# Re-dealing the max-tile, value-matmul and max-transpose schedule of the cross-attention windows

A Trainium2 kernel in raw Bass, reviewed for correctness before it was run.

## The reference

~~~python
import numpy as np
import jax
import jax.numpy as jnp
def _softmax(x, axis=-1):
    return jax.nn.softmax(x, axis=axis)
def _gelu(x):
    return jax.nn.gelu(x, approximate=True)
def _silu(x):
    return jax.nn.silu(x)
def _sigmoid(x):
    return jax.nn.sigmoid(x)
def _layernorm(x, axis=-1, eps=1e-05):
    m = jnp.mean(x, axis=axis, keepdims=True)
    v = jnp.var(x, axis=axis, keepdims=True)
    return (x - m) / jnp.sqrt(v + eps)
def _scatter_add(tgt, idx, src, axis=0):
    return tgt.at[idx].add(src)
def _segment_sum(src, seg, n):
    return jax.ops.segment_sum(src, seg, n)
kernel_name = 'mk_xattn_seq_d2_seqx_r8_91249a'
def setup_inputs(seed: int=0):
    np.random.seed(seed)
    _w = jnp.asarray
    def _rec_inputs():
        import jax
        import jax.numpy as jnp
        _rk = jax.random.key(seed)
        x = -0.0005207 + 1.001 * jax.random.normal(jax.random.fold_in(_rk, 1), (8, 56, 128), jnp.float32)
        _lenS = 56 - jax.random.randint(jax.random.fold_in(_rk, 7), (8,), 0, max(1, 56 // 4) + 1, jnp.int32)
        _lenS2 = 1500 - jax.random.randint(jax.random.fold_in(_rk, 8), (8,), 0, max(1, 1500 // 4) + 1, jnp.int32)
        _ctx_1024P = jax.random.normal(jax.random.fold_in(_rk, 11), (8, 16, 128), jnp.float32)
        _ctx_1024c = jax.random.dirichlet(jax.random.fold_in(_rk, 511), 0.3 * jnp.ones((16,), jnp.float32), (8, 1500))
        _ctx_1024t = jnp.einsum('bsk,bkd->bsd', _ctx_1024c, _ctx_1024P)
        _ctx_1024t = _ctx_1024t * jax.lax.rsqrt(jnp.mean(jnp.square(_ctx_1024t)) + 1e-12) * 0.953939
        ctx_1024 = 4.13588e-05 + 0.999923 * (_ctx_1024t + 0.3 * jax.random.normal(jax.random.fold_in(_rk, 611), (8, 1500, 128), jnp.float32))
        return (x, ctx_1024)
    x, ctx_1024 = _rec_inputs()
    def _L0_xattn_setup():
        import jax, jax.numpy as jnp
        import numpy as np
        D, H, E, K, DFF = (128, 16, 8, 2, 512)
        B, L, T = (4, 64, 256)
        EPS = 1e-05
        def _xavier(key, shape):
            fan_in, fan_out = (shape[-1], shape[-2])
            a = jnp.sqrt(6.0 / (fan_in + fan_out))
            return jax.random.uniform(key, shape, jnp.float32, -a, a)
        def _ln(x, g, b):
            m = x.mean(-1, keepdims=True)
            v = ((x - m) ** 2).mean(-1, keepdims=True)
            return (x - m) / jnp.sqrt(v + EPS) * g + b
        def _mha(q_in, kv_in, in_w, in_b, out_w, out_b):
            wq, wk, wv = jnp.split(in_w, 3, axis=0)
            bq, bk, bv = jnp.split(in_b, 3, axis=0)
            dh = D // H
            def heads(x, w, b):
                y = x @ w.T + b
                return y.reshape(x.shape[0], x.shape[1], H, dh).transpose(0, 2, 1, 3)
            q = heads(q_in, wq, bq)
            k = heads(kv_in, wk, bk)
            v = heads(kv_in, wv, bv)
            scores = jnp.einsum('bhqd,bhkd->bhqk', q, k) / jnp.sqrt(jnp.float32(dh))
            attn = jax.nn.softmax(scores, axis=-1)
            out = jnp.einsum('bhqk,bhkd->bhqd', attn, v)
            out = out.transpose(0, 2, 1, 3).reshape(q_in.shape[0], q_in.shape[1], D)
            return out @ out_w.T + out_b
        def _fuse_moe(x, ln_g, ln_b, rw, rb, fc1_w, fc1_b, fc2_w, fc2_b):
            h = _ln(x, ln_g, ln_b)
            logits = h @ rw.T + rb
            vals, idx = jax.lax.top_k(logits, K)
            gates = jax.nn.softmax(vals, axis=-1)
            N = x.shape[0] * x.shape[1]
            hf = h.reshape(N, D)
            h1 = jax.nn.gelu(jnp.einsum('nd,efd->enf', hf, fc1_w) + fc1_b[:, None, :], approximate=False)
            eo = jnp.einsum('enf,edf->end', h1, fc2_w) + fc2_b[:, None, :]
            idx_f = idx.reshape(N, K)
            gates_f = gates.reshape(N, K)
            gathered = eo[idx_f, jnp.arange(N)[:, None], :]
            mixed = (gathered * gates_f[..., None]).sum(axis=1).reshape(x.shape)
            return x + mixed
        key = jax.random.key(seed)
        ks = jax.random.split(key, 16)
        inp = {'latents': jax.random.normal(ks[0], (B, L, D), jnp.float32), 'tokens': jax.random.normal(ks[1], (B, T, D), jnp.float32), 'sa_ln_g': jnp.ones((D,)), 'sa_ln_b': jnp.zeros((D,)), 'sa_in_w': _xavier(ks[2], (3 * D, D)), 'sa_in_b': jnp.zeros((3 * D,)), 'sa_out_w': _xavier(ks[3], (D, D)), 'sa_out_b': jnp.zeros((D,)), 'ca_q_ln_g': jnp.ones((D,)), 'ca_q_ln_b': jnp.zeros((D,)), 'ca_kv_ln_g': jnp.ones((D,)), 'ca_kv_ln_b': jnp.zeros((D,)), 'ca_in_w': _xavier(ks[4], (3 * D, D)), 'ca_in_b': jnp.zeros((3 * D,)), 'ca_out_w': _xavier(ks[5], (D, D)), 'ca_out_b': jnp.zeros((D,)), 'moe_ln_g': jnp.ones((D,)), 'moe_ln_b': jnp.zeros((D,)), 'router_w': _xavier(ks[6], (E, D)), 'router_b': jnp.zeros((E,)), 'e_fc1_w': jax.vmap(lambda k: _xavier(k, (DFF, D)))(jax.random.split(ks[7], E)), 'e_fc1_b': jnp.zeros((E, DFF)), 'e_fc2_w': jax.vmap(lambda k: _xavier(k, (D, DFF)))(jax.random.split(ks[8], E)), 'e_fc2_b': jnp.zeros((E, D))}
        return inp
    _L0_xattn_all = _L0_xattn_setup()
    _L0_xattn_in = {k: v for k, v in _L0_xattn_all.items() if k in ('sa_ln_g', 'sa_ln_b', 'sa_in_w', 'sa_in_b', 'sa_out_w', 'sa_out_b', 'ca_q_ln_g', 'ca_q_ln_b', 'ca_kv_ln_g', 'ca_kv_ln_b', 'ca_in_w', 'ca_in_b', 'ca_out_w', 'ca_out_b', 'moe_ln_g', 'moe_ln_b', 'router_w', 'router_b', 'e_fc1_w', 'e_fc1_b', 'e_fc2_w', 'e_fc2_b')}
    del _L0_xattn_all
    def _L1_xattn_setup():
        import jax, jax.numpy as jnp
        import numpy as np
        D_MODEL = 128
        NUM_HEADS = 16
        HEAD_DIM = D_MODEL // NUM_HEADS
        SCALE = HEAD_DIM ** (-0.5)
        LN_EPS = 1e-05
        Q_EPS = 1e-05
        def bit_quant(W):
            gamma = jnp.mean(jnp.abs(W))
            Wq = jnp.clip(jnp.round(W / (gamma + Q_EPS)), -1.0, 1.0) * gamma
            return W + jax.lax.stop_gradient(Wq - W)
        def layer_norm(x, gamma, beta):
            mu = jnp.mean(x, axis=-1, keepdims=True)
            var = jnp.mean(jnp.square(x - mu), axis=-1, keepdims=True)
            return (x - mu) * jax.lax.rsqrt(var + LN_EPS) * gamma + beta
        key = jax.random.key(seed)
        ks = jax.random.split(key, 8)
        B, T, T_ctx, C = (4, 128, 256, D_MODEL)
        w_std = C ** (-0.5)
        return {'x': jax.random.normal(ks[0], (B, T, C), jnp.float32), 'context': jax.random.normal(ks[1], (B, T_ctx, C), jnp.float32), 'Wq': jax.random.normal(ks[2], (C, C), jnp.float32) * w_std, 'bq': jnp.zeros((C,), jnp.float32), 'Wk': jax.random.normal(ks[3], (C, C), jnp.float32) * w_std, 'bk': jnp.zeros((C,), jnp.float32), 'Wv': jax.random.normal(ks[4], (C, C), jnp.float32) * w_std, 'bv': jnp.zeros((C,), jnp.float32), 'Wo': jax.random.normal(ks[5], (C, C), jnp.float32) * w_std, 'bo': jnp.zeros((C,), jnp.float32), 'ln_gamma': jnp.ones((C,), jnp.float32), 'ln_beta': jnp.zeros((C,), jnp.float32)}
    _L1_xattn_all = _L1_xattn_setup()
    _L1_xattn_in = {k: v for k, v in _L1_xattn_all.items() if k in ('Wq', 'bq', 'Wk', 'bk', 'Wv', 'bv', 'Wo', 'bo', 'ln_gamma', 'ln_beta')}
    del _L1_xattn_all
    return {'x': x, 'ctx_1024': ctx_1024, 'L0_xattn_sa_ln_g': _L0_xattn_in['sa_ln_g'], 'L0_xattn_sa_ln_b': _L0_xattn_in['sa_ln_b'], 'L0_xattn_sa_in_w': _L0_xattn_in['sa_in_w'], 'L0_xattn_sa_in_b': _L0_xattn_in['sa_in_b'], 'L0_xattn_sa_out_w': _L0_xattn_in['sa_out_w'], 'L0_xattn_sa_out_b': _L0_xattn_in['sa_out_b'], 'L0_xattn_ca_q_ln_g': _L0_xattn_in['ca_q_ln_g'], 'L0_xattn_ca_q_ln_b': _L0_xattn_in['ca_q_ln_b'], 'L0_xattn_ca_kv_ln_g': _L0_xattn_in['ca_kv_ln_g'], 'L0_xattn_ca_kv_ln_b': _L0_xattn_in['ca_kv_ln_b'], 'L0_xattn_ca_in_w': _L0_xattn_in['ca_in_w'], 'L0_xattn_ca_in_b': _L0_xattn_in['ca_in_b'], 'L0_xattn_ca_out_w': _L0_xattn_in['ca_out_w'], 'L0_xattn_ca_out_b': _L0_xattn_in['ca_out_b'], 'L0_xattn_moe_ln_g': _L0_xattn_in['moe_ln_g'], 'L0_xattn_moe_ln_b': _L0_xattn_in['moe_ln_b'], 'L0_xattn_router_w': _L0_xattn_in['router_w'], 'L0_xattn_router_b': _L0_xattn_in['router_b'], 'L0_xattn_e_fc1_w': _L0_xattn_in['e_fc1_w'], 'L0_xattn_e_fc1_b': _L0_xattn_in['e_fc1_b'], 'L0_xattn_e_fc2_w': _L0_xattn_in['e_fc2_w'], 'L0_xattn_e_fc2_b': _L0_xattn_in['e_fc2_b'], 'L1_xattn_Wq': _L1_xattn_in['Wq'], 'L1_xattn_bq': _L1_xattn_in['bq'], 'L1_xattn_Wk': _L1_xattn_in['Wk'], 'L1_xattn_bk': _L1_xattn_in['bk'], 'L1_xattn_Wv': _L1_xattn_in['Wv'], 'L1_xattn_bv': _L1_xattn_in['bv'], 'L1_xattn_Wo': _L1_xattn_in['Wo'], 'L1_xattn_bo': _L1_xattn_in['bo'], 'L1_xattn_ln_gamma': _L1_xattn_in['ln_gamma'], 'L1_xattn_ln_beta': _L1_xattn_in['ln_beta']}
def reference(x, ctx_1024, L0_xattn_sa_ln_g, L0_xattn_sa_ln_b, L0_xattn_sa_in_w, L0_xattn_sa_in_b, L0_xattn_sa_out_w, L0_xattn_sa_out_b, L0_xattn_ca_q_ln_g, L0_xattn_ca_q_ln_b, L0_xattn_ca_kv_ln_g, L0_xattn_ca_kv_ln_b, L0_xattn_ca_in_w, L0_xattn_ca_in_b, L0_xattn_ca_out_w, L0_xattn_ca_out_b, L0_xattn_moe_ln_g, L0_xattn_moe_ln_b, L0_xattn_router_w, L0_xattn_router_b, L0_xattn_e_fc1_w, L0_xattn_e_fc1_b, L0_xattn_e_fc2_w, L0_xattn_e_fc2_b, L1_xattn_Wq, L1_xattn_bq, L1_xattn_Wk, L1_xattn_bk, L1_xattn_Wv, L1_xattn_bv, L1_xattn_Wo, L1_xattn_bo, L1_xattn_ln_gamma, L1_xattn_ln_beta):
    import jax
    import jax.numpy as jnp
    def _L0_xattn_ref(latents, tokens, sa_ln_g, sa_ln_b, sa_in_w, sa_in_b, sa_out_w, sa_out_b, ca_q_ln_g, ca_q_ln_b, ca_kv_ln_g, ca_kv_ln_b, ca_in_w, ca_in_b, ca_out_w, ca_out_b, moe_ln_g, moe_ln_b, router_w, router_b, e_fc1_w, e_fc1_b, e_fc2_w, e_fc2_b):
        import jax, jax.numpy as jnp
        import numpy as np
        D, H, E, K, DFF = (128, 16, 8, 2, 512)
        B, L, T = (4, 64, 256)
        EPS = 1e-05
        def _xavier(key, shape):
            fan_in, fan_out = (shape[-1], shape[-2])
            a = jnp.sqrt(6.0 / (fan_in + fan_out))
            return jax.random.uniform(key, shape, jnp.float32, -a, a)
        def _ln(x, g, b):
            m = x.mean(-1, keepdims=True)
            v = ((x - m) ** 2).mean(-1, keepdims=True)
            return (x - m) / jnp.sqrt(v + EPS) * g + b
        def _mha(q_in, kv_in, in_w, in_b, out_w, out_b):
            wq, wk, wv = jnp.split(in_w, 3, axis=0)
            bq, bk, bv = jnp.split(in_b, 3, axis=0)
            dh = D // H
            def heads(x, w, b):
                y = x @ w.T + b
                return y.reshape(x.shape[0], x.shape[1], H, dh).transpose(0, 2, 1, 3)
            q = heads(q_in, wq, bq)
            k = heads(kv_in, wk, bk)
            v = heads(kv_in, wv, bv)
            scores = jnp.einsum('bhqd,bhkd->bhqk', q, k) / jnp.sqrt(jnp.float32(dh))
            attn = jax.nn.softmax(scores, axis=-1)
            out = jnp.einsum('bhqk,bhkd->bhqd', attn, v)
            out = out.transpose(0, 2, 1, 3).reshape(q_in.shape[0], q_in.shape[1], D)
            return out @ out_w.T + out_b
        def _fuse_moe(x, ln_g, ln_b, rw, rb, fc1_w, fc1_b, fc2_w, fc2_b):
            h = _ln(x, ln_g, ln_b)
            logits = h @ rw.T + rb
            vals, idx = jax.lax.top_k(logits, K)
            gates = jax.nn.softmax(vals, axis=-1)
            N = x.shape[0] * x.shape[1]
            hf = h.reshape(N, D)
            h1 = jax.nn.gelu(jnp.einsum('nd,efd->enf', hf, fc1_w) + fc1_b[:, None, :], approximate=False)
            eo = jnp.einsum('enf,edf->end', h1, fc2_w) + fc2_b[:, None, :]
            idx_f = idx.reshape(N, K)
            gates_f = gates.reshape(N, K)
            gathered = eo[idx_f, jnp.arange(N)[:, None], :]
            mixed = (gathered * gates_f[..., None]).sum(axis=1).reshape(x.shape)
            return x + mixed
        q = _ln(latents, sa_ln_g, sa_ln_b)
        x = latents + _mha(q, q, sa_in_w, sa_in_b, sa_out_w, sa_out_b)
        qc = _ln(x, ca_q_ln_g, ca_q_ln_b)
        kv = _ln(tokens, ca_kv_ln_g, ca_kv_ln_b)
        x = x + _mha(qc, kv, ca_in_w, ca_in_b, ca_out_w, ca_out_b)
        return _fuse_moe(x, moe_ln_g, moe_ln_b, router_w, router_b, e_fc1_w, e_fc1_b, e_fc2_w, e_fc2_b)
    def _L1_xattn_ref(x, context, Wq, bq, Wk, bk, Wv, bv, Wo, bo, ln_gamma, ln_beta):
        import jax, jax.numpy as jnp
        import numpy as np
        D_MODEL = 128
        NUM_HEADS = 16
        HEAD_DIM = D_MODEL // NUM_HEADS
        SCALE = HEAD_DIM ** (-0.5)
        LN_EPS = 1e-05
        Q_EPS = 1e-05
        def bit_quant(W):
            gamma = jnp.mean(jnp.abs(W))
            Wq = jnp.clip(jnp.round(W / (gamma + Q_EPS)), -1.0, 1.0) * gamma
            return W + jax.lax.stop_gradient(Wq - W)
        def layer_norm(x, gamma, beta):
            mu = jnp.mean(x, axis=-1, keepdims=True)
            var = jnp.mean(jnp.square(x - mu), axis=-1, keepdims=True)
            return (x - mu) * jax.lax.rsqrt(var + LN_EPS) * gamma + beta
        B, T, C = x.shape
        T_ctx = context.shape[1]
        residual = x
        xn = layer_norm(x, ln_gamma, ln_beta)
        q = xn @ bit_quant(Wq).T + bq
        k = context @ bit_quant(Wk).T + bk
        v = context @ bit_quant(Wv).T + bv
        q = q.reshape(B, T, NUM_HEADS, HEAD_DIM)
        k = k.reshape(B, T_ctx, NUM_HEADS, HEAD_DIM)
        v = v.reshape(B, T_ctx, NUM_HEADS, HEAD_DIM)
        scores = jnp.einsum('bqhd,bkhd->bhqk', q, k) * SCALE
        probs = jax.nn.softmax(scores, axis=-1)
        out = jnp.einsum('bhqk,bkhd->bqhd', probs, v).reshape(B, T, C)
        return residual + (out @ bit_quant(Wo).T + bo)
    x = _L0_xattn_ref(x, ctx_1024, L0_xattn_sa_ln_g, L0_xattn_sa_ln_b, L0_xattn_sa_in_w, L0_xattn_sa_in_b, L0_xattn_sa_out_w, L0_xattn_sa_out_b, L0_xattn_ca_q_ln_g, L0_xattn_ca_q_ln_b, L0_xattn_ca_kv_ln_g, L0_xattn_ca_kv_ln_b, L0_xattn_ca_in_w, L0_xattn_ca_in_b, L0_xattn_ca_out_w, L0_xattn_ca_out_b, L0_xattn_moe_ln_g, L0_xattn_moe_ln_b, L0_xattn_router_w, L0_xattn_router_b, L0_xattn_e_fc1_w, L0_xattn_e_fc1_b, L0_xattn_e_fc2_w, L0_xattn_e_fc2_b)
    x = _L1_xattn_ref(x, ctx_1024, L1_xattn_Wq, L1_xattn_bq, L1_xattn_Wk, L1_xattn_bk, L1_xattn_Wv, L1_xattn_bv, L1_xattn_Wo, L1_xattn_bo, L1_xattn_ln_gamma, L1_xattn_ln_beta)
    return x
_drawn_inputs = setup_inputs
def setup_inputs(seed=0):
    import zlib
    import numpy as np
    out = dict(_drawn_inputs(seed))
    spreads = {'L0_xattn_sa_ln_g': (1.0, 0.2),
     'L0_xattn_sa_ln_b': (0.0, 0.1),
     'L0_xattn_sa_in_b': (0.0, 0.1),
     'L0_xattn_sa_out_b': (0.0, 0.1),
     'L0_xattn_ca_q_ln_g': (1.0, 0.2),
     'L0_xattn_ca_q_ln_b': (0.0, 0.381),
     'L0_xattn_ca_kv_ln_g': (1.0, 0.2),
     'L0_xattn_ca_kv_ln_b': (0.0, 0.1),
     'L0_xattn_ca_in_b': (0.0, 0.1),
     'L0_xattn_ca_out_b': (0.0, 0.1),
     'L0_xattn_moe_ln_g': (1.0, 0.2),
     'L0_xattn_moe_ln_b': (0.0, 0.1),
     'L0_xattn_router_b': (0.0, 0.1),
     'L0_xattn_e_fc1_b': (0.0, 0.1),
     'L0_xattn_e_fc2_b': (0.0, 0.1),
     'L1_xattn_bq': (0.0, 0.8),
     'L1_xattn_bk': (0.0, 0.8),
     'L1_xattn_bv': (0.0, 0.1),
     'L1_xattn_bo': (0.0, 0.1),
     'L1_xattn_ln_gamma': (1.0, 0.6),
     'L1_xattn_ln_beta': (0.0, 0.8)}
    factors = {}
    for name, (base, spread) in spreads.items():
        noise = np.random.default_rng([zlib.crc32(name.encode()), seed]).standard_normal(out[name].shape)
        drawn = base * np.exp(spread * noise) if base else spread * noise
        out[name] = jnp.asarray(drawn.astype(out[name].dtype))
    for name, factor in factors.items():
        out[name] = (out[name] * factor).astype(out[name].dtype)
    return out
~~~

## The kernel before

This version passed the check below.

Parts that the change does not touch are left out, as marked.

~~~python
from contextlib import ExitStack
import numpy as np
import concourse.bass as bass
from concourse import mybir
ALU = mybir.AluOpType
ACT = mybir.ActivationFunctionType
AX = mybir.AxisListType
F32 = mybir.dt.float32
BF16 = mybir.dt.bfloat16
B, L, D, T = 8, 56, 128, 1500
H, DH = 16, 8
E, DFF = 8, 512
EPS = 1e-5
N = B * L
TT, TP = 4, 112
PAIRS = H // 2
PR = 2 * DH
K_PART = (0, 0, 0, 1, 1, 2)
Q_PART = (0, 1, 2, 0, 1, 0)
TERMS = len(K_PART)
SROWS = TERMS * PR
MROWS = 2
KROWS = SROWS + MROWS
PC = 2 * L
KC = 125
NCH = T // KC
STEPS = NCH
HSTEP = STEPS // 2
TPAD = KC * (NCH - 1) + 128
THIRD = T // 3
CPT = NCH // 3
VW = 9
VCOLS = 160
SCALE = float(DH) ** -0.5
TILES = PAIRS * 3
CPE = DFF // D
FC1_AHEAD = 2
CHUNKS = E * CPE
HT, HN = TT // 2, N // 2
PTB = 4
WB = 3
N_LN = 5
RB0, TRI0 = 3 * D, 3 * D + E
K_STEP, V_STEP, BACK_STEP, FORTH_STEP, CTX_STEP = 0, 4, 7, 11, STEPS - 3
Q2_STEP, Q1_STEP = 1, 10
START_TILES = 18
def spread_tiles(own, per):
    tiles = [(0, j) for j in range(TILES - own, TILES)] + [(1, j) for j in range(TILES)]
    assert sum(per) == len(tiles)
    return [tiles[sum(per[:k]):sum(per[:k + 1])] for k in range(STEPS)]
STEP_TILES = spread_tiles(0, (3, 3, 3, 2, 2, 2, 2, 2, 1, 1, 2, 1))
OWN_MX_STEP, NEXT_MX_STEP = 1, 6
FIRST_TILES = spread_tiles(TILES - START_TILES, (3, 3, 3, 3, 2, 2, 3, 3, 2, 2, 2, 2))
FIRST_OWN_MX_STEP, FIRST_NEXT_MX_STEP = 3, 8
OUT_AT, LN_AT, ROUTER_AT, GATES_AT, B2_AT = (5, 10), (6, 10), (6, 11), (7, 9), (7, 11)
LN5_AT, Q2_AT = (0, 10), (1, 10)
SPLIT2_AT = ((1, 11), (2, 0), (2, 1))
TERNARY_AT = ((4, 5), (4, 6), (4, 7), (4, 9), (4, 10), (4, 11), (5, 4), (5, 5), (5, 6), (5, 7), (5, 9))
TAIL_BACK, TAIL_FORTH, TAIL_OUT, TAIL_LN, TAIL_ROUTER, TAIL_GATES, TAIL_B2 = 1, 3, 5, 9, 11, 18, 20
TAIL_EXP, V0_PLACE = 15, 10
V0_LN, V0_Q, V0_MAX = 4, 6, 21
V0_TILES = {i: ((2 * (i - 13), 2 * (i - 13) + 1) if i < 19 else (i - 7,)) for i in range(13, CHUNKS - 1)}
SA_STEPS = B + 4
SA_PIECES = {1: (("t", 0, 0), ("t", 0, 1)), 2: (("t", 0, 2),), 3: (("k", 0, 0),), 4: (("k", 0, 1),),
             5: (("k", 0, 2),), 7: (("t", 1, 0),), 8: (("t", 1, 1),), 9: (("t", 1, 2),)}
class Unit:
    def __init__(self, s, it, c):
        self.s, self.it, self.c = s, it, c
        self.par = c % 2
        self.u = c if it is None else it * 2 + c
    def __add__(self, d):
        return Unit(self.s, self.it, self.c + d)
    def exists(self):
        return 0 <= self.c < B
    def later(self, d):
        g = B * self.s + self.c + d
        return Unit(g // B, None, g % B) if g < 2 * B else None
    def first(self):
        return self.s == 0 and self.c == 0
    def tiles(self, k):
        if not (self + 1).exists():
            return []
        return FIRST_TILES[k] if self.first() else STEP_TILES[k]
    def mx_steps(self):
        return (FIRST_OWN_MX_STEP, FIRST_NEXT_MX_STEP) if self.first() else (OWN_MX_STEP, NEXT_MX_STEP)
    def count(self, per, off):
        base = (B * self.s + self.c) * per + off
        return base if self.it is None else self.it * (2 * per) + base
    def pass_par_count(self, per, off):
        base = self.c // 2 * per + off
        return base if self.it is None else self.it * per + base
    def par_count(self, per, off):
        base = (B // 2 * self.s + self.c // 2) * per + off
        return base if self.it is None else self.it * per + base
def wait(eng, sem, value):
    if not isinstance(value, int) or value > 0:
        eng.wait_ge(sem, value)
def run_windows(s, window):
    for u in range(B):
        window(Unit(s, None, u))
OUT_PARTS = (range(TT), range(0, HT), range(HT, TT), range(0, HT), range(HT, HT + 1), range(HT + 1, TT))
OUT_LAYER = (0, 1, 1, 2, 2, 2)
OUT_MISC = (1, 3, 4)
def token_tiles(n):
    return range(TT) if n < 2 else range(HT * (n % 2), HT * (n % 2 + 1))
def build_kernel(nc, x_in, ctx_in, ctxT_in, watt_in, vec_in, rows_in, rwT_in, w1T_in, w2T_in, b2_in,
                 ident_in, mask_in, out):
    with ExitStack() as ctx:
        def sb(name, shape, dt=F32):
            return ctx.enter_context(nc.sbuf_tensor(name, shape, dt))
        def sem(name):
            return ctx.enter_context(nc.semaphore(name))
        ST = ctx.enter_context(nc.psum_tensor("ST", [128, 2, 2, 512], F32))
        SM = ctx.enter_context(nc.psum_tensor("SM", [128, 2, 512], F32))
        PO = ctx.enter_context(nc.psum_tensor("PO", [128, 512], F32))
        MI = ctx.enter_context(nc.psum_tensor("MI", [128, 512], F32))
        MX = [ST[0:MROWS * 4, k % 2, 0, 4 * PC:4 * PC + L].bitcast(BF16) for k in (NEXT_MX_STEP, OWN_MX_STEP)]
        MX_APART = MI[0:MROWS * 4, 0:L].bitcast(BF16)
        OT = ST[:, FORTH_STEP % 2, 1, 4 * PC:4 * PC + L]
        ident = sb("ident", [128, 128])
        identb = sb("identb", [128, 128], BF16)
        vec = sb("vec", [128, 3 * WB + 2 * N_LN + E * CPE])
# ... lines 123 to 155 left out
        PT = pts[:].rearrange("p (b c n) -> p b c n", b=PTB, c=2)
# ... lines 157 to 190 left out
        K_BANKS = (ST[:, 0, 0], ST[:, 0, 1], MI)
# ... lines 192 to 205 left out
        X_LN = (LN_SA, LN_CAQ, LN_MOE, LN_MOE, LN_L1, LN_L1)
# ... lines 207 to 253 left out
        def _(sp):
# ... lines 255 to 258 left out
            def load_ctx(n):
                if n.it is not None or n.c >= 2:
                    sp.wait_ge(xt_full, (n + -2).count(3, 3))
                src = ctx_in[bass.ds(n.u, 1)].rearrange("a (p c) d -> (a p) c d", c=NCH)
# ... lines 263 to 281 left out
            def load_qall(n):
                cols = slice(0, N) if n == 0 else slice(HN * (n - 1), HN * n)
                for part, ready in enumerate((q1_ready, q2_ready, q3_ready)):
                    sp.wait_ge(ready, n + 1)
# ... lines 286 to 294 left out
            def restack(n, half):
                split = n.count(3, 3)
                if n.s or n.it is not None or n.c >= 2:
                    sp.wait_ge(st_full, (n + -2).count(STEPS, HSTEP * (half + 1)))
                sp.wait_ge(k3_done, split)
                for t in range(TERMS):
# ... lines 301 to 303 left out
            def place(n, half):
                if n.s == 0 and n.c == 1:
                    sp.wait_ge(qall_loaded, 16 * TERMS)
                if n.s == 1 and n.c in (1, B // 2):
                    sp.wait_ge(qall_loaded, 16 * TERMS * (2 + n.c // (B // 2)))
                if n.s or n.c >= 2:
                    sp.wait_ge(st_full, (n + -2).count(STEPS, HSTEP * (half + 1)))
                pairs = slice(4 * half, 4 * half + 4)
                for hh in range(2):
# ... lines 313 to 315 left out
            def window(n):
                nxt, k_unit, xT_unit = n.later(1), n.later(2), n.later(3)
                if (n + 1).exists() and not (n.s == 1 and n.c == 0):
                    place(n + 1, 1)
                    restack(n + 1, 1)
                if n.s == 0 and n.c == B - 1:
                    restack(nxt, 1)
                if n.s == 1 and n.c == 2:
                    load_qall(2)
                if n.s == 0 and (n + 4).exists():
                    load_ctx(n + 4)
                if (n + 2).exists():
                    place(n + 2, 0)
                if k_unit is not None:
                    restack(k_unit, 0)
                if xT_unit is not None and xT_unit.s == 1:
                    load_xT(xT_unit)
                if n.s == 0 and n.c in (3, 4):
# ... lines 334 to 347 left out
            restack(v0 + 1, 1)
            sp.wait_ge(pv_done, Unit(0, None, B - 1).count(STEPS, STEPS))
            for e in range(5, E):
                load_expert(e)
# ... lines 352 to 467 left out
        def _(act):
# ... lines 469 to 493 left out
            def evac_v(n, i):
                act.wait_ge(vp_full, n.count(3, i + 1))
                if i == 0:
                    if n.s == 0 and n.c < 2:
                        act.wait_ge(v_ones, 2)
                    else:
                        act.wait_ge(pv_done, (n + -2).count(STEPS, STEPS))
                dst = vaug[n.par][:, CPT * i:CPT * (i + 1), 0:H * VW].rearrange(
                    "k b (h c) -> k b h c", c=VW)[:, :, :, 0:DH]
# ... lines 503 to 516 left out
            def exp_step(n, k):
                act.wait_ge(st_full, n.count(STEPS, k + 1))
                wait(act, pv_done, n.count(STEPS, k + 1 - PTB))
                nc.scalar.activation(PT[:, k % PTB], ST[:, k % 2, :, 0:4 * PC], ACT.Exp, scale=SCALE
                                     ).then_inc(exp_done, 1)
            def evac_po(n):
                act.wait_ge(pv_done, n.count(STEPS, STEPS))
                nc.scalar.activation(po[:], PO[:, 0:2 * PC], ACT.Copy).then_inc(po_evac, 1)
            def evac_on(n, bank=OT):
# ... lines 526 to 551 left out
            def start_pass():
# ... lines 553 to 557 left out
                shift(first, 0)
                evac_xT(first + 2, (2,))
            act.wait_ge(ld_x, 32)
            nc.scalar.activation(identb[:], ident[:], ACT.Copy).then_inc(identb_ready, 1)
# ... lines 562 to 566 left out
            def evac_piece(kind, unit, third):
                n = Unit(0, None, unit)
                if kind == "t":
                    evac_xT(n, (third,))
                else:
                    evac_k(n, third)
            for i in range(SA_STEPS):
# ... lines 574 to 589 left out
                if 0 <= i - 2 < B:
# ... lines 591 to 593 left out
                    nc.scalar.activation(po[:], PO[:, 0:2 * PC], ACT.Copy).then_inc(sa_po, 1)
                if len(pieces) > 1:
                    evac_piece(*pieces[1])
            for i in range(3):
# ... lines 598 to 624 left out
        def _(dve):
            def token_stats(n):
                if n == 0:
                    dve.wait_ge(ld_x, 32)
                elif n >= 4:
                    dve.wait_ge(expert_added, E * (n - 3))
                else:
                    dve.wait_ge(x_added, n)
                ts = token_tiles(n)
# ... lines 634 to 649 left out
            def token_gain(n):
# ... lines 651 to 653 left out
                cols = slice(TP * token_tiles(n)[0], TP * (token_tiles(n)[-1] + 1))
                src = SM[:, 0, 0:N] if n < 2 else MI[:, 0:HN]
                nc.vector.tensor_scalar(hT[:, cols], src, ln_vec(X_LN[n], 0), ln_vec(X_LN[n], 1),
                                        ALU.mult, ALU.add).then_inc(hT_ready, 1)
            def split_q(n, parts=range(3)):
                c = slice(0, N) if n == 0 else slice(HN * (n - 1), HN * n)
                src, layer = (SM[:, 0, 0:N], 1) if n == 0 else (MI[:, 0:HN], 2)
                if 0 in parts:
                    dve.wait_ge(qp_full, n + 1)
# ... lines 663 to 700 left out
            def reduce_tile(n, j, banks=2):
                dve.wait_ge(sm_full, n.count(TILES, j + 1))
                nc.vector.tensor_reduce(mxp[:, j // 3, j % 3:j % 3 + 1], tile_bank(j, banks), AX.X,
                                        ALU.max).then_inc(sm_red, 1)
            def max_parts(n, half):
                dve.wait_ge(sm_red, n.count(TILES, TILES // 2 * (half + 1)))
                nc.vector.tensor_reduce(nmx[:], mxp[:, 4 * half:4 * half + 4], AX.X, ALU.max, negate=True
                                        ).then_inc(nmx_ready, 1)
                wait(dve, mx_full, n.count(2, half))
# ... lines 710 to 713 left out
            def place_q(n, half):
# ... lines 715 to 717 left out
                if n.s:
                    dve.wait_ge(st_full, (n + -2).count(STEPS, HSTEP * (half + 1)))
                pairs = slice(4 * half, 4 * half + 4)
                for hh in range(2):
# ... lines 722 to 724 left out
                last.then_inc(qst_ready, 1)
            def normalise(back, full, rden_sem, done, full_at, rden_at, par):
                dve.wait_ge(full, full_at)
                heads = back[0:L, 0:H * VW].rearrange("q (h x) -> q h x", x=VW)
                nc.vector.reciprocal(rden[:], heads[:, :, DH]).then_inc(rden_sem, 1)
                dve.wait_ge(rden_sem, rden_at)
                nc.vector.tensor_tensor(on[:, par], heads[:, :, 0:DH],
                                        rden[:].unsqueeze(2).broadcast_to([L, H, DH]), ALU.mult).then_inc(done, 1)
            def normalise_unit(n):
                normalise(MI, pot_full, rden_ready, norm_done, n.count(1, 1), n.count(1, 1), n.par)
            def add_projection(n):
                dve.wait_ge(op_full, n + 1)
                ts = OUT_PARTS[n]
                t = slice(ts[0], ts[-1] + 1)
                bank = MI if n in OUT_MISC else PO
                nc.vector.tensor_tensor(xt[:, t], xt[:, t],
                                        bank[0:TP, 0:D * len(ts)].rearrange("p (t d) -> p t d", d=D),
                                        ALU.add).then_inc(x_added, 1)
            def router_ranks(h):
# ... lines 744 to 755 left out
                nc.vector.tensor_tensor(cmp[:, 1, t], other, mine, ALU.is_equal)
                nc.vector.tensor_reduce(top[:, 0, t], lg[:, t], AX.X, ALU.max).then_inc(cmp_ready, 1)
                dve.wait_ge(cmp_ready, 3 * h + 1)
                eq = cmp[:, 1, t].rearrange("p t e f -> p t (e f)")
# ... lines 760 to 789 left out
            def add_expert(h, e):
                dve.wait_ge(fc2_step, CHUNKS * h + CPE * (e + 1))
                if e == 0:
                    dve.wait_ge(gates_ready, h + 1)
                    dve.wait_ge(b2_added, h + 1)
                wait(dve, expert_added, E * h + e)
                for t in range(HT):
                    tile = HT * h + t
                    last = nc.vector.scalar_tensor_tensor(
                        out=xt[:, tile], in0=ST[0:TP, 1, e % 2, D * t:D * (t + 1)], scalar=gates[:, tile, e:e + 1],
                        in1=xt[:, tile], op0=ALU.mult, op1=ALU.add)
                last.then_inc(expert_added, 1)
            def ternary_weights(m):
                if m == 0:
                    dve.wait_ge(gam_ready, 1)
                    nc.vector.tensor_scalar(thr[:, 0], gam[:], EPS, 0.5, ALU.add, ALU.mult)
                    nc.vector.tensor_scalar(thr[:, 1], gam[:], EPS, -0.5, ALU.add, ALU.mult).then_inc(thr_ready, 1)
                if 1 <= m <= 4:
                    w = m - 1
                    dve.wait_ge(thr_ready, 1)
                    nc.vector.tensor_scalar(wt[:, 0, w], watt[:, 2, w], thr[:, 0, w:w + 1], None, ALU.is_gt)
                    nc.vector.tensor_scalar(wt[:, 1, w], watt[:, 2, w], thr[:, 1, w:w + 1], None, ALU.is_lt
                                            ).then_inc(tern1, 1)
                if m == 5:
                    dve.wait_ge(tern1, 4)
                    nc.vector.tensor_tensor(wt[:, 0], wt[:, 0], wt[:, 1], ALU.subtract).then_inc(tern2, 1)
                if 6 <= m <= 9:
                    w = m - 6
                    dve.wait_ge(tern2, 1)
                    nc.vector.scalar_tensor_tensor(out=wt[:, 1, w], in0=wt[:, 0, w], scalar=gam[:, w:w + 1],
                                                   in1=watt[:, 2, w], op0=ALU.mult, op1=ALU.subtract).then_inc(tern3, 1)
                if m == 10:
                    dve.wait_ge(tern3, 4)
                    nc.vector.tensor_tensor(watt[:, 2], watt[:, 2], wt[:, 1], ALU.add).then_inc(wq_ready, 1)
            def window(n):
                nxt, k_unit = n + 1, n.later(2)
                ln_unit = n + 4 if n.s == 0 and (n + 4).exists() else None
                if not nxt.exists():
                    max_parts(n, 1)
                for k in range(STEPS):
                    tiles = n.tiles(k)
                    if tiles:
                        reduce_tile(n + tiles[0][0], tiles[0][1])
                        if k == 0 and not n.first():
                            max_parts(n, 1)
                    if k == BACK_STEP + 1 and (n + -1).exists():
                        normalise_unit(n + -1)
                    if nxt.exists():
                        for ahead, j in tiles[1:]:
                            reduce_tile(n + ahead, j)
                            if not ahead and j == TILES - 1:
                                max_parts(n, 1)
                        if (1, TILES // 2 - 1) in tiles:
                            max_parts(nxt, 0)
                    if 0 <= k - K_STEP - 1 < 3 and k_unit is not None:
                        k_second_part(k_unit, k - K_STEP - 1)
                    if n.s == 0 and (n.c, k) in TERNARY_AT:
                        ternary_weights(TERNARY_AT.index((n.c, k)))
                    if n.s == 0 and (n.c, k) == OUT_AT:
                        add_projection(1)
                    if n.s == 0 and (n.c, k) == (5, 11):
                        token_stats(2)
                    if n.s == 0 and (n.c, k) == (6, 9):
                        token_normalise(2)
                    if n.s == 0 and (n.c, k) == LN_AT:
                        token_gain(2)
                    if n.s == 0 and (n.c, k) == (7, 0):
                        router_ranks(0)
                    if n.s == 0 and (n.c, k) == (7, 5):
                        router_gates(0)
                    if n.s == 0 and (n.c, k) == GATES_AT:
                        copy_gates(0)
                    if n.s == 1 and (n.c, k) == (0, 4):
                        token_stats(5)
                    if n.s == 1 and (n.c, k) == (0, 9):
                        token_normalise(5)
                    if n.s == 1 and (n.c, k) == (0, 11):
                        token_gain(5)
                    if n.s == 1 and (n.c, k) in SPLIT2_AT:
                        split_q(2, (SPLIT2_AT.index((n.c, k)),))
                    if n.s == 1 and (n.c, k) == (7, 5):
                        add_projection(3)
                    if n.s == 1 and (n.c, k) == (7, 11):
                        add_projection(4)
                    if ln_unit is not None:
                        if k in (5, 6, 7, 8):
                            ctx_stats(ln_unit, range(3 * (k - 5), 3 * (k - 4)))
                        if k == 10:
                            dve.wait_ge(cstat_ready, ln_unit.count(1, 1))
                            ctx_aggregate(ln_unit)
            every = range(NCH)
            u0, u1 = Unit(0, None, 0), Unit(0, None, 1)
            nc.vector.memset(vaug_sa[:], 1.0).then_inc(v_ones, 1)
            token_stats(0)
# ... lines 884 to 896 left out
            for i in range(SA_STEPS):
                if i < B:
                    dve.wait_ge(sa_sm_full, i + 1)
                    wait(dve, sa_sub, i)
                    scores = SM[0:PC, 0, 0:N].rearrange("q (p k) -> q p k", p=PAIRS)
                    nc.vector.tensor_reduce(nmx_sa[:], scores, AX.X, ALU.max, negate=True).then_inc(sa_max, 1)
                    dve.wait_ge(sa_max, i + 1)
                    wait(dve, sa_tp_full, i - 1)
# ... lines 905 to 935 left out
            ctx_aggregate(u0 + 3)
            first = u0
            place_q(first, 0)
            for j in range(START_TILES):
                reduce_tile(first, j, banks=4)
                if j == 3:
                    place_q(first, 1)
                if j in (1, 4, 7):
                    k_second_part(first + 1, j // 3)
                if j == TILES // 2 - 1:
                    max_parts(first, 0)
            run_windows(0, window)
            add_b2(0)
            v0 = Unit(1, None, 0)
            for i in range(CHUNKS):
                if i == TAIL_BACK:
                    normalise_unit(Unit(0, None, B - 1))
                if i == TAIL_OUT:
                    add_projection(2)
# ... lines 955 to 970 left out
            for i in range(CHUNKS):
# ... lines 972 to 978 left out
                for j in V0_TILES.get(i, ()):
                    reduce_tile(v0, j)
                    if j == TILES // 2 - 1:
                        max_parts(v0, 0)
                if i % CPE == CPE - 1:
                    add_expert(1, i // CPE)
            run_windows(1, window)
            normalise_unit(Unit(1, None, B - 1))
            add_projection(5)
        @block.tensor
        def _(pe):
            mm = nc.tensor.matmul
            def misc_free(prev):
                if prev is not None:
                    pe.wait_ge(*prev)
            def transpose_tokens(n, prev=None):
                misc_free(prev)
                pe.wait_ge(xn_ready, n + 1)
                for i, t in enumerate(token_tiles(n)):
                    bank = SM[:, 0] if n < 2 else MI
                    last = nc.tensor.transpose(bank[:, TP * i:TP * (i + 1)], xn[:, t], ident[0:TP, 0:TP])
                last.then_inc(lnt_full, 1)
                return hT_ready, n + 1
            def project_q(n, ln, prev=None):
                misc_free(prev)
                pe.wait_ge(hT_ready, ln + 1)
                if n == 0:
                    mm(SM[:, 0, 0:N], watt[:, 1, 0], hT[:], start=True, stop=True).then_inc(qp_full, 1)
                else:
                    mm(MI[:, 0:HN], watt[:, 2, 0], hT[:, HN * (n - 1):HN * n], start=True, stop=True
                       ).then_inc(qp_full, 1)
                return qf_ready, n + 1
            def project_out(n, done, prev=None):
                misc_free(prev)
                layer = OUT_LAYER[n]
                bank = MI if n in OUT_MISC else PO
                for i, t in enumerate(OUT_PARTS[n]):
                    tile = bank[0:TP, D * i:D * (i + 1)]
                    mm(tile, ones_row[:], rows[0:1, D * layer:D * (layer + 1)], start=True, stop=False)
                    if i == 0:
                        pe.wait_ge(*done)
                    last = mm(tile, attnT[:, TP * t:TP * (t + 1)], watt[:, layer, 3], start=False, stop=True)
                last.then_inc(op_full, 1)
                return x_added, n + 1
# ... lines 1023 to 1052 left out
            def project_k(n, i, prev, bank=MI):
                misc_free(prev)
                if n.s == 0:
                    pe.wait_ge(xt_evac, n.count(3, i + 1))
                else:
                    pe.wait_ge(ld_xT[n.par], n.pass_par_count(16, 16))
                mm(bank[:, 0:THIRD], watt[:, n.s + 1, 1], xT[n.par][:, THIRD * i:THIRD * (i + 1)],
# ... lines 1060 to 1075 left out
            def transpose_max(n, half):
                if n.first() and half == 0:
                    pe.wait_ge(identb_ready, 1)
                pe.wait_ge(mparts_ready, n.count(2, half + 1))
                bank = MX_APART if n.s == 1 and n.c == 0 and half == 0 else MX[half]
                nc.tensor.transpose(bank, mparts[:].rearrange("q m p -> q (m p)"),
                                    identb[0:PC, 0:PC]).then_inc(mx_full, 1)
            def transpose_po(back):
                rows_of = ident[:].rearrange("k (p x) -> k p x", x=32)
                for half in range(2):
                    for hh in range(2):
                        at = 4 * VW * (2 * half + hh)
                        last = mm(back[0:L, at:at + 4 * VW], po[:, PC * half + L * hh:PC * half + L * (hh + 1)],
                                  rows_of[:, :, VW * hh:VW * (hh + 1)], start=True, stop=True,
                                  skip_group_check=True)
# ... lines 1091 to 1100 left out
            def scores(n, k):
                half = k // HSTEP
                if k % HSTEP == 0:
                    pe.wait_ge(shift_loaded[half][n.par], n.par_count(16, 16))
                wait(pe, exp_done, n.count(STEPS, k - 1))
                for cc in range(2):
                    at = KC * (2 * (k % HSTEP) + cc)
# ... lines 1108 to 1112 left out
                if k == own_mx:
                    transpose_max(n, 1)
                if k == next_mx and (n + 1).exists():
                    transpose_max(n + 1, 0)
                if k == FORTH_STEP and (n + -1).exists():
                    output_forth(n + -1)
            def q_here(n, half):
                if n.c == 0:
                    pe.wait_ge(qst_ready, 2 * n.s + half + 1)
                else:
                    pe.wait_ge(q_placed[half][n.par], 32 * (n.s * (3 + n.par) + n.c // 2 + n.par))
            def max_tile(n, j, banks=2):
                if j == 0:
                    q_here(n, 0)
                    pe.wait_ge(kst_loaded[0][n.par], n.par_count(16 * TERMS, 16 * TERMS))
                if j == TILES // 2:
                    q_here(n, 1)
                    pe.wait_ge(kst_loaded[1][n.par], n.par_count(16 * TERMS, 16 * TERMS))
                wait(pe, sm_red, n.count(TILES, j + 1 - banks))
                at = THIRD * (j % 3)
                mm(tile_bank(j, banks), qst[n.par][0:SROWS, j // 3], kst[n.par][0:SROWS, j // 3, at:at + THIRD],
                   start=True, stop=True).then_inc(sm_full, 1)
            def values(n, k):
                half = k // HSTEP
                pe.wait_ge(exp_done, n.count(STEPS, k + 1))
                if k == 0:
                    wait(pe, po_evac, n.count(1, 0))
                if k < HSTEP:
                    pe.wait_ge(v_evac, n.count(3, (2 * k + 1) // CPT + 1))
                for cc in range(2):
                    c = 2 * (k % HSTEP) + cc
                    for p in range(4):
                        at = 2 * VW * (4 * half + p)
                        last = mm(PO[32 * p:32 * p + 32, PC * half:PC * (half + 1)], vaug[n.par][:, c, at:at + 32],
                                  PT[0:KC, k % PTB, cc, PC * p:PC * (p + 1)], start=(k == 0 and cc == 0),
                                  stop=(k % HSTEP == HSTEP - 1 and cc == 1), skip_group_check=True)
                last.then_inc(pv_done, 1)
            def window(n, prev):
                nxt, k_unit, prv = n.later(1), n.later(2), n + -1
                ln_unit = n + 3 if n.s == 0 and (n + 3).exists() else None
                for k in range(STEPS):
                    scores(n, k)
                    tiles = [(n + ahead, j) for ahead, j in n.tiles(k)]
                    if k % 2 == 0 and (k or prv.exists()):
                        of = n if k else prv
                        values(of, (k - 2) % STEPS)
                        values(of, (k - 1) % STEPS)
                    if tiles:
                        max_tile(*tiles[0])
                    for tile in tiles[1:-1]:
                        max_tile(*tile)
                    if 0 <= k - K_STEP < 3 and k_unit is not None:
                        if k_unit.s == 1 and k_unit.c == 0 and k == K_STEP:
                            pe.wait_ge(wq_ready, 1)
                        prev = project_k(k_unit, k - K_STEP, prev)
                    if k == BACK_STEP and prv.exists():
                        prev = output_back(prv, prev)
                    if 0 <= k - V_STEP < 3 and nxt is not None:
                        prev = project_v(nxt, k - V_STEP, prev)
                    if 0 <= k - CTX_STEP < 3 and ln_unit is not None:
                        prev = transpose_ctx(ln_unit, k - CTX_STEP, prev)
                    if n.s == 0 and (n.c, k) == OUT_AT:
                        prev = project_out(1, (ont_evac, B // 2), prev)
                    if n.s == 0 and (n.c, k) == LN_AT:
                        prev = transpose_tokens(2, prev)
                    if n.s == 0 and (n.c, k) == ROUTER_AT:
                        prev = router(0, prev)
                    if n.s == 0 and (n.c, k) == GATES_AT:
                        prev = transpose_gates(0, prev)
                    if n.s == 0 and (n.c, k) == B2_AT:
                        prev = project_b2(0, prev)
                    if n.s == 1 and (n.c, k) == LN5_AT:
                        prev = transpose_tokens(5, prev)
                    if n.s == 1 and (n.c, k) == Q2_AT:
                        prev = project_q(2, 5, prev)
                    if n.s == 1 and (n.c, k) == (7, 3):
                        prev = project_out(3, (ont_evac, B + B // 2), prev)
                    if n.s == 1 and (n.c, k) == (7, 10):
                        prev = project_out(4, (ont_evac, B + B - 2), prev)
                    if len(tiles) > 1:
                        max_tile(*tiles[-1])
                return prev
            def run_pass(s, prev):
                for c in range(B):
                    prev = window(Unit(s, None, c), prev)
                return prev
            u0, u1 = Unit(0, None, 0), Unit(0, None, 1)
            pe.wait_ge(ld_x, 32)
            transpose_tokens(0)
            pe.wait_ge(ld_w, 16)
            pe.wait_ge(hT_ready, 1)
            mm(MI[:, 0:N], watt[:, 0, 0], hT[:], start=True, stop=True).then_inc(sa_qp_full, 1)
            mm(PO[:, 0:N], watt[:, 0, 1], hT[:], start=True, stop=True).then_inc(sa_kp_full, 1)
            for i in range(2):
                for c in range(4):
                    b = 4 * i + c
                    last = mm(ST[0:L, 0, i, D * c:D * (c + 1)], hT[:, L * b:L * (b + 1)], watt[:, 0, 2],
                              start=True, stop=True)
                last.then_inc(sa_vp_full, 1)
            pe.wait_ge(sa_q, 1)
            pe.wait_ge(wabs_ready, 1)
            pe.wait_ge(padded, 1)
            mm(MI[:, 0:4], mean_w[:], wabs[:], start=True, stop=True).then_inc(gam_full, 1)
            prev = (gam_ready, 1)
            def piece(kind, unit, third, prev):
                n = Unit(0, None, unit)
                if kind == "t":
                    return transpose_ctx(n, third, prev)
                return project_k(n, third, prev)
            for i in range(SA_STEPS):
                pieces = SA_PIECES.get(i, ())
                if i < B:
                    pe.wait_ge(sa_qbd, i + 1)
                    if i == 0:
                        pe.wait_ge(sa_k, 1)
                    wait(pe, sa_sub, i)
                    for p in range(PAIRS):
                        last = mm(SM[0:PC, 0, L * p:L * (p + 1)],
                                  qbd[:, i % 2, 2 * p:2 * p + 2].rearrange("n h q -> n (h q)"),
                                  k_sa[:, L * i:L * (i + 1)], start=True, stop=True)
# ... lines 1233 to 1254 left out
                if 0 <= i - 2 < B:
# ... lines 1256 to 1266 left out
                    last.then_inc(sa_pv, 1)
                if len(pieces) > 1:
                    prev = piece(*pieces[1], prev)
                if 0 <= i - 3 < B:
# ... lines 1271 to 1280 left out
            project_q(0, 1)
            for j in range(START_TILES):
                max_tile(u0, j, banks=4)
                if j in (1, 4, 7):
                    prev = project_v(u0, j // 3, prev)
                if j in (10, 13, 16):
                    prev = transpose_ctx(u0 + 2, (10, 13, 16).index(j), prev)
                if j == TILES // 2 + 3:
                    transpose_max(u0, 0)
            prev = run_pass(0, prev)
            last, v0 = Unit(0, None, B - 1), Unit(1, None, 0)
            def fc1(h, i):
# ... lines 1293 to 1295 left out
                if g < FC1_AHEAD:
                    pe.wait_ge(exp_done, last.count(STEPS, STEPS - 1))
                else:
                    pe.wait_ge(gelu_done, g + 1 - FC1_AHEAD)
                if i == 0:
# ... lines 1301 to 1312 left out
            for i in range(FC1_AHEAD):
                fc1(0, i)
            values(last, STEPS - 2)
            values(last, STEPS - 1)
            for i in range(CHUNKS):
                if i + FC1_AHEAD < CHUNKS:
# ... lines 1319 to 1337 left out
            for i in range(CHUNKS):
# ... lines 1339 to 1345 left out
                for j in V0_TILES.get(i, ()):
                    max_tile(v0, j)
                if i == V0_MAX:
                    misc_free(prev)
# ... lines 1350 to 1352 left out
            last = Unit(1, None, B - 1)
            values(last, STEPS - 2)
            values(last, STEPS - 1)
            prev = output_back(last, prev)
            output_forth(last)
# ... lines 1358 to 1365 left out
def kernel(**inputs):
# ... lines 1367 to 1404 left out
    for name, array in arrays.items():
        feeds[f"in_{name}"] = np.ascontiguousarray(array)
        args.append(nc.dram_tensor(f"in_{name}", array.shape, F32, kind="ExternalInput").ap())
    args.append(nc.dram_tensor("out_x", (N, D), F32, kind="ExternalOutput").ap())
# ... lines 1409 to 1412 left out
~~~

## The change

The change gives each step of a window three explicit slots for max tiles: before the value matmuls, after them, and after the miscellaneous projections. The counts are set separately for the two passes. The steps at which the value matmuls run become a table read through `Unit.values`. The next unit's half-0 max transpose moves one step later, and `normalise_unit` moves one step earlier on the vector engine, so that the tensor engine waits less.

~~~diff
--- before.py
+++ after.py
@@ -43,16 +43,24 @@
 RB0, TRI0 = 3 * D, 3 * D + E
 K_STEP, V_STEP, BACK_STEP, FORTH_STEP, CTX_STEP = 0, 4, 7, 11, STEPS - 3
 Q2_STEP, Q1_STEP = 1, 10
 START_TILES = 18
+STEP_TILES = (
+    ((1, 1, 2), (0, 1, 1), (1, 1, 2), (0, 1, 0), (0, 2, 1), (0, 1, 1),
+     (0, 1, 2), (0, 0, 1), (1, 0, 0), (1, 0, 0), (0, 0, 1), (1, 0, 0)),
+    ((1, 1, 1), (0, 2, 1), (0, 2, 1), (1, 0, 0), (1, 1, 0), (1, 1, 1),
+     (0, 1, 2), (0, 0, 1), (1, 0, 0), (1, 0, 0), (1, 0, 1), (1, 0, 0)))
+FIRST_TILES = tuple((0, c - 1, 1) for c in (3, 3, 3, 3, 2, 2, 3, 3, 2, 2, 2, 2))
 def spread_tiles(own, per):
     tiles = [(0, j) for j in range(TILES - own, TILES)] + [(1, j) for j in range(TILES)]
-    assert sum(per) == len(tiles)
-    return [tiles[sum(per[:k]):sum(per[:k + 1])] for k in range(STEPS)]
-STEP_TILES = spread_tiles(0, (3, 3, 3, 2, 2, 2, 2, 2, 1, 1, 2, 1))
-OWN_MX_STEP, NEXT_MX_STEP = 1, 6
-FIRST_TILES = spread_tiles(TILES - START_TILES, (3, 3, 3, 3, 2, 2, 3, 3, 2, 2, 2, 2))
-FIRST_OWN_MX_STEP, FIRST_NEXT_MX_STEP = 3, 8
+    assert sum(map(sum, per)) == len(tiles)
+    dealt = iter(tiles)
+    return [[[next(dealt) for _ in range(count)] for count in step] for step in per]
+STEP_TILES = [spread_tiles(0, per) for per in STEP_TILES]
+FIRST_TILES = spread_tiles(TILES - START_TILES, FIRST_TILES)
+OWN_MX_STEP, NEXT_MX_STEP = 1, 7
+FIRST_OWN_MX_STEP, FIRST_NEXT_MX_STEP = 3, 9
+VALUE_STEPS, LAST_VALUE_STEPS = tuple(range(0, STEPS, 2)), tuple(range(0, STEPS, 2))
 OUT_AT, LN_AT, ROUTER_AT, GATES_AT, B2_AT = (5, 10), (6, 10), (6, 11), (7, 9), (7, 11)
 LN5_AT, Q2_AT = (0, 10), (1, 10)
 SPLIT2_AT = ((1, 11), (2, 0), (2, 1))
 TERNARY_AT = ((4, 5), (4, 6), (4, 7), (4, 9), (4, 10), (4, 11), (5, 4), (5, 5), (5, 6), (5, 7), (5, 9))
@@ -78,10 +86,20 @@
     def first(self):
         return self.s == 0 and self.c == 0
     def tiles(self, k):
         if not (self + 1).exists():
+            return [], [], []
+        return FIRST_TILES[k] if self.first() else STEP_TILES[self.s][k]
+    def value_steps(self):
+        return VALUE_STEPS if (self + 1).exists() else LAST_VALUE_STEPS
+    def values(self, k):
+        steps = self.value_steps()
+        if k not in steps:
             return []
-        return FIRST_TILES[k] if self.first() else STEP_TILES[k]
+        if k:
+            return [(self, past) for past in range(max(of for of in steps if of < k), k)]
+        prv = self + -1
+        return [(prv, past) for past in range(prv.value_steps()[-1], STEPS)] if prv.exists() else []
     def mx_steps(self):
         return (FIRST_OWN_MX_STEP, FIRST_NEXT_MX_STEP) if self.first() else (OWN_MX_STEP, NEXT_MX_STEP)
     def count(self, per, off):
         base = (B * self.s + self.c) * per + off
@@ -826,22 +844,22 @@
                 ln_unit = n + 4 if n.s == 0 and (n + 4).exists() else None
                 if not nxt.exists():
                     max_parts(n, 1)
                 for k in range(STEPS):
-                    tiles = n.tiles(k)
+                    tiles = sum(n.tiles(k), [])
                     if tiles:
                         reduce_tile(n + tiles[0][0], tiles[0][1])
                         if k == 0 and not n.first():
                             max_parts(n, 1)
-                    if k == BACK_STEP + 1 and (n + -1).exists():
-                        normalise_unit(n + -1)
                     if nxt.exists():
                         for ahead, j in tiles[1:]:
                             reduce_tile(n + ahead, j)
                             if not ahead and j == TILES - 1:
                                 max_parts(n, 1)
                         if (1, TILES // 2 - 1) in tiles:
                             max_parts(nxt, 0)
+                    if k == BACK_STEP and (n + -1).exists():
+                        normalise_unit(n + -1)
                     if 0 <= k - K_STEP - 1 < 3 and k_unit is not None:
                         k_second_part(k_unit, k - K_STEP - 1)
                     if n.s == 0 and (n.c, k) in TERNARY_AT:
                         ternary_weights(TERNARY_AT.index((n.c, k)))
@@ -1151,17 +1169,15 @@
                 nxt, k_unit, prv = n.later(1), n.later(2), n + -1
                 ln_unit = n + 3 if n.s == 0 and (n + 3).exists() else None
                 for k in range(STEPS):
                     scores(n, k)
-                    tiles = [(n + ahead, j) for ahead, j in n.tiles(k)]
-                    if k % 2 == 0 and (k or prv.exists()):
-                        of = n if k else prv
-                        values(of, (k - 2) % STEPS)
-                        values(of, (k - 1) % STEPS)
-                    if tiles:
-                        max_tile(*tiles[0])
-                    for tile in tiles[1:-1]:
-                        max_tile(*tile)
+                    front, middle, back = n.tiles(k)
+                    for ahead, j in front:
+                        max_tile(n + ahead, j)
+                    for of, past in n.values(k):
+                        values(of, past)
+                    for ahead, j in middle:
+                        max_tile(n + ahead, j)
                     if 0 <= k - K_STEP < 3 and k_unit is not None:
                         if k_unit.s == 1 and k_unit.c == 0 and k == K_STEP:
                             pe.wait_ge(wq_ready, 1)
                         prev = project_k(k_unit, k - K_STEP, prev)
@@ -1188,10 +1204,10 @@
                     if n.s == 1 and (n.c, k) == (7, 3):
                         prev = project_out(3, (ont_evac, B + B // 2), prev)
                     if n.s == 1 and (n.c, k) == (7, 10):
                         prev = project_out(4, (ont_evac, B + B - 2), prev)
-                    if len(tiles) > 1:
-                        max_tile(*tiles[-1])
+                    for ahead, j in back:
+                        max_tile(n + ahead, j)
                 return prev
             def run_pass(s, prev):
                 for c in range(B):
                     prev = window(Unit(s, None, c), prev)
~~~

## The check

The check is the build for the chip, then a run in the instruction-level simulator with its race detector on. The run must end, and the outputs must be finite and agree with the reference within bounds. The ways it can end:

A. it passes
B. a data race: two accesses to the same memory (SBUF, PSUM or DRAM) that nothing orders, a PSUM bank conflict among them
C. a semaphore race: a wait that different increments can meet, or an increment or clear that is not ordered with a wait and can change what the wait sees
D. deadlock or hang: instructions wait on each other for ever, whether the build finds the cycle, the simulator stops, or the run times out
E. NaN or inf turns up in an output or on the way
F. wrong values: finite, but they differ from the reference by more than the check allows
G. a read of memory that was never written or still holds another tile's data, or an access out of bounds
H. the build refuses the kernel: no space, an operand or instruction that the hardware rules do not allow, or a check of the builder such as low-precision accumulation
I. the chip stops the program with an error

## The review, before the run

**Tile counts.** The pass-0 table sums to 4+2+4+1+3+2+3+1+1+1+1+1 = 24. Pass 1 sums to 3+3+3+1+2+3+3+1+1+1+2+1 = 24. `FIRST_TILES` still gives 30 = 6+24. The vector engine flattens the slots with `sum(n.tiles(k), [])`, the order in which the tensor engine issues them, so `sm_full` and `sm_red` stay aligned. The empty case `[], [], []` also flattens.

**Values.** `VALUE_STEPS` is 0, 2, …, 10. Step k > 0 yields (k-2, k-1) and step 0 yields 10 and 11 of the previous unit, as before. The `pv_done` and `po_evac` counts do not change.

**Front tiles before values.** At step 0, tile 0 of n+1 now precedes the last two value steps of n-1. It needs `q_placed[0]`, `kst_loaded[0]` and `sm_red` of tile 22 of n. `place` and `restack` for n+1 wait on `st_full` of n-1, which is already complete. `exp_step(n, 1)` needs only ten value steps of n-1. No cycle found.

**Max parts.** Tile 11 falls at step 4 in both tables and at step 6 in the first window, ahead of transposes at 7 and 9. The half-1 parts are made after the first tile of step 0, ahead of the transpose at step 1. Safe.

**Normalise at step 7.** `output_back` is issued before that step's back tile and does not need it. The next `MI` writer in a window with a previous unit comes at step 9 or later. `normalise_unit` waits `pot_full`. Safe.

**Max-transpose bank.** `MX` is built from `k % 2 for k in (NEXT_MX_STEP, OWN_MX_STEP)`. Moving `NEXT_MX_STEP` from 6 to 7 moves `MX[0]` from `ST[0:8, 0, 0, 448:504]` to `ST[0:8, 1, 0, 448:504]`, the same bytes as `MX[1]`. Inside windows this agrees with the score bank of steps 7, 9, 1 and 3. The two uses lie six steps apart, with `exp_done` waits between them. `OT` is in `ST[:, 1, 1]`, another bank. Pass 1's first half-0 transpose uses `MX_APART`.

**The start loop before pass 0** is the exception. It runs `max_tile(u0, j, banks=4)` and, at `j == TILES // 2 + 3` = 15, calls `transpose_max(u0, 0)`, which writes `MX[0]`. `tile_bank` is not shown, but the version that passed constrains it:

- The two extra banks hold tiles 14 and 15 last, because tiles 16 and 17 return to the `SM` pair that the two-bank scheme continues with.
- `max_tile(17)` waits only `sm_red` ≥ 14, so tiles 14 and 15 may be unreduced when `scores(u0, 0)` writes `ST[:, 0]`. Its `shift_loaded` wait descends from tile 11 only. The extra banks therefore cannot be in `ST[:, 0]`.
- `MI` is taken by `project_v` and `transpose_ctx` in the same loop.
- `ST[:, 1, 0]` and `ST[:, 1, 1]` fit. Tile 18 waits `sm_red` ≥ 17 before `scores(u0, 1)` first writes that pair. `PO` plus one of them is possible but less natural.

With that mapping, tile 14 occupies columns 0:500 of `ST[:, 1, 0]` on partitions 0:112. The transpose now writes columns 448:504 on partitions 0:8 of the same bank. Its only wait on the vector engine is `mparts_ready` ≥ 1, which that engine gives after tile 11. `max_tile(15)` proves `sm_red` ≥ 12 at most.

`reduce_tile(first, 14)` waits `sm_full` ≥ 15, which does not cover the later transpose. The tensor write and the vector read overlap in bytes with nothing ordering them. The scalar engine's read of `MX[0]` also shares the bank with that reduce. The Trainium skill's "PSUM — Partial Sum Buffer" page says two engines on one bank and quadrant at once collide, even at disjoint columns. Before the change, `MX[0]` sat in `ST[:, 0, 0]`, clear of these tiles.

The corrupted maxima would only shift a softmax, so values might survive, but the race detector should report the overlap first.

**Numerics and build.** No operand shape or dtype changes.

Least trusted place: `transpose_max(u0, 0)` in the start loop, with the new parity of `MX[0]`.

Chances: A 13, B 74, C 1, D 5, E 1, F 3, G 1, H 1, I 1.

Forecast: B.

## The result

The version failed with a data race.

~~~text
PsumBankConflict: PSUM bank conflict (core 0): PE WRITE(ST) and the earlier DVE READ(ST) both use PSUM bank 2, partitions 0-31, and nothing orders them: the earlier instruction is DVE instruction #210 and engine PE is only synchronized with DVE instructions through #209. Two engines may not access one 2048-byte PSUM bank within the same 32-partition quadrant at the same time, reads included and whether or not their bytes overlap (here partitions 0-111 on DVE and 0-7 on PE): the bank is one single-ported RAM per partition and the hardware does not arbitrate. On trn2 the NEFF runs to completion and NRT reports TRAINIUM_NC_ERROR_TYPE_PSUM_COLLISION (NRT_EXEC_COMPLETED_WITH_ERR, code 1004), a colliding read can return corrupted data and a colliding Activation or DVE write is mostly dropped; measured for every pairing of a PE write, an Activation read or write and a DVE read or write in one block, clean across quadrants and across banks. Order the two with a semaphore wait, or put them on different banks. (neuron-cc's scheduler fences such pairs, in a pass concourse does not run; Tile serializes the accesses to each PSUM bank.)
Prior Instruction I-2672 : DVE TensorReduce wait:S[sm_full]>=13 out=[dt.float32@mxp_set+12:[[24, 112], [1, 1]]] in=[dt.float32@ST_set+1024:[[2048, 112], [1, 500]]] op=AluOpType.max axis=AxisListType.X  update:S[sm_red]++1
Current Instruction I-4602 :  PE Matmult wait:S[mparts_ready]>=1 out=[dt.bfloat16@ST_set+2944:[[4096, 8], [1, 112]]] in=[dt.bfloat16@identb_set:[[128, 112], [1, 112]], dt.bfloat16@mparts_set:[[8, 112], [1, 8]]] start_tensor_calc=True stop_tensor_calc=True is_transpose=True tile_size=(128, 32) tile_position=(0, 0)  update:S[mx_full]++1
~~~

## The repair

A later version passed the same check. Against the failing version:

~~~diff
--- before.py
+++ after.py
@@ -51,20 +51,20 @@
      (0, 1, 2), (0, 0, 1), (1, 0, 0), (1, 0, 0), (1, 0, 1), (1, 0, 0)))
 FIRST_TILES = tuple((0, c - 1, 1) for c in (3, 3, 3, 3, 2, 2, 3, 3, 2, 2, 2, 2))
 def spread_tiles(own, per):
     tiles = [(0, j) for j in range(TILES - own, TILES)] + [(1, j) for j in range(TILES)]
     assert sum(map(sum, per)) == len(tiles)
     dealt = iter(tiles)
     return [[[next(dealt) for _ in range(count)] for count in step] for step in per]
 STEP_TILES = [spread_tiles(0, per) for per in STEP_TILES]
 FIRST_TILES = spread_tiles(TILES - START_TILES, FIRST_TILES)
-OWN_MX_STEP, NEXT_MX_STEP = 1, 7
-FIRST_OWN_MX_STEP, FIRST_NEXT_MX_STEP = 3, 9
+OWN_MX_STEP, NEXT_MX_STEP = 1, 8
+FIRST_OWN_MX_STEP, FIRST_NEXT_MX_STEP = 3, 8
 VALUE_STEPS, LAST_VALUE_STEPS = tuple(range(0, STEPS, 2)), tuple(range(0, STEPS, 2))
 OUT_AT, LN_AT, ROUTER_AT, GATES_AT, B2_AT = (5, 10), (6, 10), (6, 11), (7, 9), (7, 11)
 LN5_AT, Q2_AT = (0, 10), (1, 10)
 SPLIT2_AT = ((1, 11), (2, 0), (2, 1))
 TERNARY_AT = ((4, 5), (4, 6), (4, 7), (4, 9), (4, 10), (4, 11), (5, 4), (5, 5), (5, 6), (5, 7), (5, 9))
 TAIL_BACK, TAIL_FORTH, TAIL_OUT, TAIL_LN, TAIL_ROUTER, TAIL_GATES, TAIL_B2 = 1, 3, 5, 9, 11, 18, 20
 TAIL_EXP, V0_PLACE = 15, 10
 V0_LN, V0_Q, V0_MAX = 4, 6, 21
 V0_TILES = {i: ((2 * (i - 13), 2 * (i - 13) + 1) if i < 19 else (i - 7,)) for i in range(13, CHUNKS - 1)}
~~~

## Why

**The fault.** One changed line causes it: `OWN_MX_STEP, NEXT_MX_STEP = 1, 7`. The line after it, `FIRST_OWN_MX_STEP, FIRST_NEXT_MX_STEP = 3, 9`, does not enter `MX`. `NEXT_MX_STEP` is also an address. `MX` is built from `ST[0:MROWS * 4, k % 2, 0, 4 * PC:4 * PC + L]` for `k in (NEXT_MX_STEP, OWN_MX_STEP)`, so moving 6 to 7 moves `MX[0]` from `ST[:, 0, 0]` to `ST[:, 1, 0]`.

Inside the windows the step and the bank moved together. The start loop before pass 0 also calls `transpose_max(u0, 0)`, at `j == TILES // 2 + 3`, which is 15. That call has no step number, and it follows `MX[0]` wherever the constant puts it.

**The message, worked out.**

- The vector read starts at `ST_set+1024`. A partition of `ST` holds 2048 fp32 in four banks of 512, so this is `ST[:, 1, 0]`, bank 2.
- It waits `sm_full` >= 13 and writes `mxp_set+12`. `reduce_tile` waits for j + 1 and writes `mxp[:, j // 3, j % 3:j % 3 + 1]`, so this is tile 12.
- The tensor write starts at `ST_set+2944` in bf16, which is fp32 element 1472 = 1024 + 448, and 448 is `4 * PC`. This is the new `MX[0]`, in bank 2. It covers columns 448:504 on partitions 0-7, and tile 12 covers columns 0:500 on partitions 0-111.

**What was ordered.** On the tensor engine the transpose follows `max_tile(15)`, which waits `sm_red` >= 15 + 1 - 4 = 12, so tiles 0 to 11 are reduced. The transpose waits `mparts_ready` >= 1. That comes from `max_parts(first, 0)`, which the vector engine runs after tile 11 and before tile 12. Neither wait covers tile 12's reduce, the thirteenth. This agrees with "only synchronized with DVE instructions through #209", where the reduce is #210.

**The repair.** Its only edits are the two constants: `NEXT_MX_STEP` from 7 to 8 and `FIRST_NEXT_MX_STEP` from 9 to 8. The first puts `MX[0]` back in `ST[:, 0, 0]`, bank 0, where the earlier passing version had it. This is a cure and does not merely quiet the checker: the transpose and tile 12 no longer share a bank.

The second edit keeps the first window's step at the parity of the bank. With `MX[0]` in `ST[:, 0, 0]` and step 9 kept, `scores(u0, 9)` would have waited `exp_done` for 8 steps, 0 to 7. The exponential of step 8 reads `ST[:, 0]`, and no printed wait would hold it before that transpose (not run).

The tile tables, the three slots, `Unit.values` and the moved `normalise_unit` stay as they were in the failing version, so they are not the cause.

**Not settled.** `tile_bank` is left out. The `j + 1 - banks` wait suggests that each bank is used again every four tiles. Tile 16 would then overwrite `MX[0]` right after the transpose, with no printed wait for its reader. The run stopped earlier and does not show this. What values the collision would have produced is not shown either.

## On a chip

Yes, harm is possible wherever the two accesses overlap in time. The Trainium skill's "PSUM — Partial Sum Buffer" page reports, measured on trn2, that a TensorE write against a VectorE read in one bank and quadrant raises `PSUM_COLLISION` (status 1004) and that the colliding read mostly gets wrong data. Whether this kernel's timing would make them meet is not shown.

## The review in hindsight

The forecast was right, and the step that decided it was reading `k % 2` in the `MX` line as an address and then following `MX[0]` to its one printed write outside the windows, `transpose_max(u0, 0)` in the start loop. The bank, the columns 448:504, the partitions 0:8 and the missing wait all match the message. The bound that `max_tile(15)` proves only `sm_red` ≥ 12 is exact.

One detail was wrong. The review wrote "The two extra banks hold tiles 14 and 15 last, because tiles 16 and 17 return to the `SM` pair". The tool shows tile 12 in `ST[:, 1, 0]`.

That sentence assumed the mapping and did not test the other arrangement. The printed waits also allow tiles 16 and 17 in `ST[:, 1]`: tiles 18, 19 and 20 of the first window's step 0 wait `sm_red` up to 19 before `scores(u0, 1)` writes there. `tile_bank` is left out, so the mapping could not be read directly.

The argument that ruled out `ST[:, 0]` survives the correction. `max_tile(17)` proves only `sm_red` ≥ 14, so the last tiles could still be unreduced at `scores(u0, 0)`.

## What to carry to other kernels

When a schedule constant also picks a buffer, through a parity or a modulus, moving a step by one moves an address; list every use of that buffer, above all those in prologue loops that have no step number. At each such use, count the semaphore values that the writer has really waited for against the last reader of the new bank. Compare whole PSUM banks per 32-partition quadrant, and not only the bytes, since two engines in one bank and quadrant need an ordering even at disjoint columns.
